# A change to a kernel

A Trainium2 kernel in raw Bass. Each change is traced through the code before it is run; then its result is given, and at the end why.

## The inputs

From the reference program:

~~~python
kernel_name = 'mk_sandwich_d1_jaxref_r8_f96c2a'
~~~

The reference program's inputs, by name, type and shape:

~~~text
L0_attn_x: float32 [1, 2048, 128]
L0_attn_Wq: float32 [128, 128]
L0_attn_bq: float32 [128]
L0_attn_Wk: float32 [128, 128]
L0_attn_bk: float32 [128]
L0_attn_Wv: float32 [128, 128]
L0_attn_bv: float32 [128]
L0_attn_Wo: float32 [128, 128]
L0_attn_bo: float32 [128]
L0_ffn_w1_w: float32 [512, 128]
L0_ffn_w1_s: float32 [512]
L0_ffn_w2_w: float32 [512, 128]
L0_ffn_w2_s: float32 [512]
L0_ffn_h1_w: float32 [512, 512]
L0_ffn_h1_s: float32 [512]
L0_ffn_h2_w: float32 [512, 512]
L0_ffn_h2_s: float32 [512]
L0_ffn_w3_w: float32 [128, 512]
L0_ffn_w3_s: float32 [128]
~~~

## The kernel

This version passes the check below. Parts that the changes do not touch are left out, as marked.

~~~python
import numpy as np
import concourse.bass as bass
from concourse import mybir
from contextlib import ExitStack
T = 2048
C = 128
H = 16
D = C // H
P = 128
HG = 4
G = H // HG
CH = 512
NC = T // CH
TPC = CH // P
F = 512
FT = F // P
PARTS = 3
KR = PARTS * PARTS * D
VW = D + 1
EPS = 1e-5
LOWEST = -3.0e38
ROPE_BASE = 10000.0
COLS = NC * HG * CH
STEPS = sum(TPC * (c + 1) for c in range(NC))
FIRST_STEP = [sum(TPC * (b + 1) for b in range(c)) for c in range(NC)]
# ... lines 26 to 50 stand in the diff
        t[engine] = start + cost
# ... lines 52 to 83 stand in the diff
            dve_due.remove(due)
            dve_task(due[1], due[0])
    if in_loop:
        for c in range(CUT_CHUNK):
# ... lines 88 to 133 stand in the diff
            if not dve_due:
                break
            due = min(dve_due)
            dve_due.remove(due)
            dve_task(due[1], due[0])
            continue
        start, _, kind, item = min(found, key=lambda f: (max(f[0], t["pe"]), f[1]))
        if dve_due and min(dve_due)[0] < start and start > t["pe"]:
            t["pe"] = max(t["pe"], min(dve_due)[0])
            dve_catch_up(t["pe"])
# ... lines 144 to 209 stand in the diff
    ALU, ACT, AX = mybir.AluOpType, mybir.ActivationFunctionType, mybir.AxisListType
    parts_dram = nc.dram_tensor("parts_dram", [2, NC, PARTS, D, H * CH], bf16, kind="Internal").ap()
    ctx = ExitStack()
    with ctx:
        def sb(name, shape, dt=f32):
            return ctx.enter_context(nc.sbuf_tensor(name, shape, dt))
        def sem(name):
            return ctx.enter_context(nc.semaphore(name))
        QA = sb("QA", [P, COLS], bf16)
        KM = sb("KM", [P, COLS], bf16)
        KE = sb("KE", [P, COLS], bf16)
        PR = sb("PR", [P, RING, HG, CH])
        VA = sb("VA", [P, G, T // P, HG, VW])
        VG = sb("VG", [P, T // P, HG, VW])
        X = sb("X", [P, T // P, C])
# ... lines 225 to 229 left out
        pieces3 = sb("pieces3", [P, TPC, PARTS, 2 * C], bf16)
        piecesT = sb("piecesT", [P, 2 * PARTS, CH], bf16)
# ... lines 232 to 238 left out
        identb = sb("identb", [P, P], bf16)
        mask = sb("mask", [P, CH])
        rope = sb("rope", [P, T // P, 2, 2, D // 2])
        junk = sb("junk", [P, 4, CH], bf16)
        mpart = sb("mpart", [P, HG * TPC, NC])
        mx = sb("mx", [P, HG * TPC])
        mres = sb("mres", [P, HG * TPC])
        mneg = sb("mneg", [P, P], bf16)
# ... lines 247 to 259 left out
        def tile2(at):
            return work[:, at:at + TPC * 2 * C].rearrange("p (j n) -> p j n", j=TPC)
        qk, ra, rb, qr, qres = (tile2(n * TPC * 2 * C) for n in range(5))
        w12 = work[:, 0:2 * F].rearrange("p (a n) -> p a n", a=2)
        h1 = work[:, 2 * F:2 * F + FT * F].rearrange("p (k n) -> p k n", k=FT)
        h2 = work[:, 2 * F + FT * F:2 * F + 2 * FT * F].rearrange("p (k n) -> p k n", k=FT)
# ... lines 266 to 272 stand in the diff
        xn_turned, xt_ready, qkv_ready = sem("xn_turned"), sem("xt_ready"), sem("qkv_ready")
        qk_ready, ra_ready, qr_ready = sem("qk_ready"), sem("ra_ready"), sem("qr_ready")
        hi_ready, res_ready, mid_ready = sem("hi_ready"), sem("res_ready"), sem("mid_ready")
        lo_ready, pt_turned, pt_copied = sem("lo_ready"), sem("pt_turned"), sem("pt_copied")
        pt_stored = sem("pt_stored")
        nh_ready = sem("nh_ready")
        q_loaded = [sem(f"q_loaded{c}") for c in range(NC)]
        km_loaded = [sem(f"km_loaded{c}") for c in range(NC)]
        ke_loaded = [sem(f"ke_loaded{c}") for c in range(NC)]
# ... lines 282 to 288 stand in the diff
        o_copied, o_turned = sem("o_copied"), sem("o_turned")
        at_ready, a_turned, aT_ready = sem("at_ready"), sem("a_turned"), sem("aT_ready")
        proj_ready, proj_used = sem("proj_ready"), sem("proj_used")
        x2n_ready, x2n_turned = sem("x2n_ready"), sem("x2n_turned")
        x2t_ready = sem("x2t_ready")
        mlp_loaded = sem("mlp_loaded")
        up_ready, silu_done, up_used = sem("up_ready"), sem("silu_done"), sem("up_used")
        g1_in, g1_done, g2_in, g2_done = sem("g1_in"), sem("g1_done"), sem("g2_in"), sem("g2_done")
        y_ready, y_used, o_ready, o_stored = sem("y_ready"), sem("y_used"), sem("o_ready"), sem("o_stored")
        vstep = sem("vstep")
        alone = sem("alone")
# ... lines 300 to 302 left out
        def _(sp):
            for s in from_base:
                sp.sem_inc(s, BASE)
            sp.dma_start(X[:, :, :], x_in.rearrange("(t p) f -> p t f", p=P)).then_inc(x_loaded, 16)
            sp.dma_start(ident[:, :], ident_in).then_inc(w_loaded, 16)
            sp.dma_start(wqkv[:, :], wqkv_in).then_inc(w_loaded, 16)
            sp.dma_start(bqkv[:, :], bqkv_in.broadcast_to([P, 3 * C])).then_inc(w_loaded, 16)
            sp.dma_start(rope[:, :, :, :, :].rearrange("p t a b f -> p (t a b f)"), rope_in).then_inc(w_loaded, 16)
            sp.dma_start(mask[:, :], mask_in).then_inc(c_loaded, 16)
            sp.dma_start(wo[:, :], wo_in).then_inc(c_loaded, 16)
            sp.dma_start(bo[:, :], bo_in.broadcast_to([P, C])).then_inc(c_loaded, 16)
            sp.dma_start(s3[:, :], s3_in.broadcast_to([P, C])).then_inc(c_loaded, 16)
            sp.dma_start(scales[:, :, :].rearrange("p a m -> p (a m)"), scales_in).then_inc(c_loaded, 16)
            sp.dma_start(KE[KR:KR + PARTS, :], ones_in).then_inc(ones_loaded, 16)
            def load_q(g, c):
                for a in range(PARTS):
                    q = parts_dram[0, c, a, :, bass.ds(g * HG * CH, HG * CH)]
                    sp.dma_start(QA[a * PARTS * D:(a + 1) * PARTS * D, c * HG * CH:(c + 1) * HG * CH],
                                 q.unsqueeze(0).broadcast_to([PARTS, D, HG * CH])).then_inc(q_loaded[c], 16)
            def load_k(dst, loaded, g, c):
                for a in range(PARTS):
# ... lines 324 to 331 stand in the diff
            for c in range(NC):
                sp.wait_ge(pt_copied, TPC * (c + 1) + BASE)
                for i in range(2 * PARTS):
                    sp.dma_start(parts_dram[i // PARTS, c, i % PARTS].rearrange("d (h s) -> h d s", h=H),
                                 piecesT[:, i, :]).then_inc(pt_stored, 16)
                sp.wait_ge(pt_stored, 96 * (c + 1) + BASE)
                load_q(0, c)
                load_k(KM, km_loaded, 0, c)
                load_k(KE, ke_loaded, 0, c)
            sp.dma_start(w12[:, :, :].rearrange("p a n -> p (a n)"), w12_in).then_inc(mlp_loaded, 16)
            sp.dma_start(h1, h1_in.rearrange("(k p) n -> p k n", p=P)).then_inc(mlp_loaded, 16)
            sp.dma_start(h2, h2_in.rearrange("(k p) n -> p k n", p=P)).then_inc(mlp_loaded, 16)
            sp.dma_start(w3, w3_in.rearrange("(k p) n -> p k n", p=P)).then_inc(mlp_loaded, 16)
# ... lines 345 to 351 stand in the diff
                        load_q(g + dg, c)
                    elif kind == "ke":
                        sp.wait_ge(st_ready, 2 * (STEPS * (g + dg - 1) + FIRST_STEP[NC - 1] + TPC * (c + 1)))
# ... lines 355 to 361 stand in the diff
            with sp.Fori(0, G - 1) as g:
                stretch(g, LOOP["sp"])
            stretch(G - 1, [item for item in END["sp"] if item[0] == "neg"])
            with sp.Fori(0, NC) as c:
                sp.wait_ge(o_ready, c + 1)
                sp.dma_start(out_dram[bass.ds(c * CH, CH), :].rearrange("(j p) f -> p j f", p=P),
                             ob[:, :, :]).then_inc(o_stored, 16)
            sp.wait_ge(o_stored, 16 * NC + BASE)
        @block.tensor
        def _(pe):
            pe.wait_ge(w_loaded, 64)
            pe.wait_ge(idb_ready, 1)
            with pe.Fori(0, NC) as c:
                pe.wait_ge(xn_ready, c + 1)
                for j in range(TPC):
                    last = nc.tensor.transpose(PS[:, MAXB, j * P:(j + 1) * P], XN[:, j, :], ident[:, :])
                last.then_inc(xn_turned, 1)
                pe.wait_ge(xt_ready, c + 1)
                for j in range(TPC):
                    pe.wait_ge(qk_ready, TPC * c + BASE)
                    nc.tensor.matmul(PS[:, j, 0:3 * C], XT[:, j * P:(j + 1) * P], wqkv[:, :],
                                     start=True, stop=True).then_inc(qkv_ready, 1)
                for j in range(TPC):
                    pe.wait_ge(lo_ready, TPC * c + j + 1 + BASE)
                    if j >= 2:
# ... lines 387 to 428 stand in the diff
                            pe.wait_ge(negs_loaded[c], 16 * (grp + 1) + BASE)
                            pe.wait_ge(ke_loaded[c], 48 * (grp + 1))
                            if c == 0:
                                pe.wait_ge(ones_loaded, 16)
                        n = 2 * (FIRST_STEP[c] + kt) + h // 2
                        if h % 2 == 0 and not (isinstance(grp, int) and grp == 0 and n < 2):
                            pe.wait_ge(exp_done, 2 * STEPS * grp + n - 1)
                        k0 = (kt // TPC * HG + h) * CH + kt % TPC * P
                        q0 = (c * HG + h) * CH + off
                        last = nc.tensor.matmul(PS[:, h, off:CH], KE[0:KR + PARTS, k0:k0 + P],
                                                QA[0:KR + PARTS, q0:q0 + CH - off], start=True, stop=True)
# ... lines 440 to 446 stand in the diff
                        else:
                            pe.wait_ge(exp_done, 2 * (STEPS * grp + step + 1))
                        if kt == 0 and c == 0:
# ... lines 450 to 479 stand in the diff
                                                    wo[:, :], start=True, stop=True)
# ... lines 481 to 495 stand in the diff
                for m in range(FT):
                    if m >= 2:
                        pe.wait_ge(up_used, FT * c + m - 1 + BASE)
                    else:
                        pe.wait_ge(g2_done, FT * c + BASE)
                    for a in range(2):
                        last = nc.tensor.matmul(PS[:, 2 * (m % 2) + a, :], w12[:, a, m * P:(m + 1) * P],
# ... lines 503 to 505 left out
                for k in range(FT):
                    pe.wait_ge(up_used, FT * c + k + 1 + BASE)
                    for m in range(FT):
                        last = nc.tensor.matmul(PS[:, 4 + m, :], h1[:, k, m * P:(m + 1) * P], hA[:, k, :],
# ... lines 510 to 512 left out
                for k in range(FT):
                    pe.wait_ge(g1_done, FT * c + k + 1)
                    for m in range(FT):
                        last = nc.tensor.matmul(PS[:, m, :], h2[:, k, m * P:(m + 1) * P], hB[:, k, :],
# ... lines 517 to 519 left out
                for k in range(FT):
                    pe.wait_ge(g2_done, FT * c + k + 1 + BASE)
                    for j in range(TPC):
                        last = nc.tensor.matmul(PS[:, 4 + j, 0:C], hC[:, k, j * P:(j + 1) * P], w3[:, k, :],
# ... lines 524 to 526 left out
        def _(act):
            with act.Fori(0, NC) as c:
                act.wait_ge(xn_turned, c + 1 + BASE)
                act.wait_ge(qkv_ready, TPC * c + BASE)
                nc.scalar.activation(XT[:, :], PS[:, MAXB, :], ACT.Copy).then_inc(xt_ready, 1)
# ... lines 532 to 534 left out
                    nc.scalar.activation(pieces3[:, j, 0, :], qr[:, j, :], ACT.Copy).then_inc(hi_ready, 1)
                for j in range(TPC):
                    act.wait_ge(res_ready, TPC * c + j + 1)
                    nc.scalar.activation(pieces3[:, j, 1, :], qres[:, j, :], ACT.Copy).then_inc(mid_ready, 1)
# ... lines 539 to 545 stand in the diff
                for item in items:
                    c, grp = item[2], g + item[1]
                    if item[0] == "exp":
                        _, _, _, kt, off, pr = item
                        step = FIRST_STEP[c] + kt
                        if pr == 0 and not (isinstance(grp, int) and grp == 0 and step < RING):
                            act.wait_ge(pv_done, STEPS * grp + step - RING + 1)
                        act.wait_ge(st_ready, 2 * (STEPS * grp + step) + pr + 1)
                        nc.scalar.activation(PR[:, step % RING, 2 * pr:2 * pr + 2, off:CH],
                                             PS[:, 2 * pr:2 * pr + 2, off:CH], ACT.Exp).then_inc(exp_done, 1)
                    else:
                        act.wait_ge(pv_done, STEPS * grp + FIRST_STEP[c] + TPC * (c + 1))
                        if not (isinstance(grp, int) and grp == 0 and c == 0):
                            act.wait_ge(o_turned, NC * grp + c)
                        nc.scalar.activation(OT[:, :], PS[:, OB, :], ACT.Copy).then_inc(o_copied, 1)
            stretch(0, START["act"])
            with act.Fori(0, G - 1) as g:
                stretch(g, LOOP["act"])
            stretch(G - 1, END["act"])
            with act.Fori(0, NC) as c:
                for m in range(FT):
# ... lines 567 to 571 left out
                    nc.scalar.activation(silu[:, m % 2, :], PS[:, 2 * (m % 2), :], ACT.Silu,
                                         scale=scales[:, 0, m:m + 1]).then_inc(silu_done, 1)
                for m in range(FT):
                    act.wait_ge(g1_in, FT * c + m + 1)
                    nc.scalar.activation(hB[:, m, :], PS[:, 4 + m, :], ACT.Gelu,
                                         scale=scales[:, 2, m:m + 1]).then_inc(g1_done, 1)
                for m in range(FT):
                    act.wait_ge(g2_in, FT * c + m + 1)
                    nc.scalar.activation(hC[:, m, :], PS[:, m, :], ACT.Gelu,
                                         scale=scales[:, 3, m:m + 1]).then_inc(g2_done, 1)
        @block.gpsimd
        def _(pool):
# ... lines 584 to 602 left out
            def stretch(g, items):
                for item in items:
                    c, grp = item[2], g + item[1]
                    if item[0] == "rsqrt":
                        rsqrt(NC + 2 * c + item[3] + 1)
                    else:
                        _, _, _, kt, off = item
                        step = FIRST_STEP[c] + kt
                        pool.wait_ge(exp_done, 2 * (STEPS * grp + step + 1))
                        pool.sem_inc(alone, 1)
                        diag = PR[:, step % RING, :, off:off + P]
                        nc.gpsimd.affine_select(out=diag, in_=diag, compare_op=ALU.is_ge, fill=0.0, base=0,
                                                pattern=[[0, HG], [1, P]],
                                                channel_multiplier=-1).then_inc(masked, 1)
            stretch(0, START["pool"])
            with pool.Fori(0, G - 1) as g:
                stretch(g, LOOP["pool"])
            stretch(G - 1, END["pool"])
# ... lines 621 to 623 left out
        def _(dve):
# ... lines 625 to 629 left out
            def norm_stats(src, n):
# ... lines 631 to 633 left out
                dve.sem_inc(alone, 1)
# ... lines 635 to 642 left out
            nc.vector.memset(VA[:, :, :, :, D:VW].rearrange("p g t h v -> p (g t h) v"), 1.0)
            dve.wait_ge(w_loaded, 64)
            nc.vector.tensor_copy(identb[:, :], ident[:, :]).then_inc(idb_ready, 1)
            dve.wait_ge(x_loaded, 16)
            LINKS_P = 2 + TPC
            with dve.Fori(0, NC) as c:
                base[0], count[0] = LINKS_P * c, 0
                norm_stats(lambda j: X[:, bass.ds(TPC * c + j, 1), :].rearrange("p t f -> p (t f)"), c + 1)
                dve.wait_ge(xn_turned, c + BASE)
                for j in range(TPC):
                    last = normed(XN[:, j, :], X[:, bass.ds(TPC * c + j, 1), :].rearrange("p t f -> p (t f)"), j)
                last.then_inc(xn_ready, 1)
                for j in range(TPC):
                    dve.wait_ge(qkv_ready, TPC * c + j + 1 + BASE)
                    v = VA[:, :, bass.ds(TPC * c + j, 1), :, 0:D].rearrange("p g t h d -> p g (t h) d")
                    nc.vector.tensor_tensor(v, PS[:, j, 2 * C:3 * C].rearrange("p (g h d) -> p g h d", g=G, d=D),
                                            bqkv[:, 2 * C:3 * C].rearrange("p (g h d) -> p g h d", g=G, d=D), ALU.add)
                    nc.vector.tensor_tensor(qk[:, j, :], PS[:, j, 0:2 * C], bqkv[:, 0:2 * C],
# ... lines 661 to 678 left out
            nc.vector.memset(mneg[:, :], 0.0)
            dve.wait_ge(c_loaded, 80)
            dve.wait_ge(pt_copied, NC * TPC + BASE)
            nc.vector.memset(PS[:, OB, :], 0.0).then_inc(o_clear, 1)
            def stretch(g, items, links):
                base[0], count[0] = links, 0
                for item in items:
                    kind, c = item[0], item[2]
# ... lines 687 to 706 stand in the diff
                        link(nc.vector.scalar_tensor_tensor(out=mres[:, :], in0=mx[:, :], scalar=-1.0, in1=hi,
                                                            op0=ALU.mult, op1=ALU.subtract))
# ... lines 709 to 724 stand in the diff
                        nc.vector.tensor_tensor(dst.rearrange("p j (h d) -> p j h d", d=D), o[:, :, :, 0:D],
                                                r.broadcast_to([P, TPC, HG, D]), ALU.mult).then_inc(at_ready, 1)
                    elif kind == "a_copy":
                        dve.wait_ge(a_turned, c + 1)
                        nc.vector.tensor_copy(aT[:, :], PS[:, MISC, :]).then_inc(aT_ready, 1)
                    elif kind == "ln":
                        dve.wait_ge(proj_ready, c + 1)
                        y = PS[:, MISC, :].rearrange("p (j f) -> p j f", j=TPC)
                        bias = bo[:, :].unsqueeze(1).broadcast_to([P, TPC, C])
                        nc.vector.tensor_tensor(yb[:, :, :], y, bias, ALU.add).then_inc(proj_used, 1)
                        dve.wait_ge(proj_used, c + 1)
# ... lines 736 to 741 left out
                        xc = X[:, TPC * c:TPC * (c + 1), :]
                        link(nc.vector.tensor_tensor(xc, xc, yn[:, :, :], ALU.add))
                        norm_stats(lambda j: X[:, TPC * c + j, :], NC + 2 * c + 2)
                        for j in range(TPC):
                            last = normed(yn[:, j, :], X[:, TPC * c + j, :], j)
                        last.then_inc(x2n_ready, 1)
                    elif kind == "x_copy":
                        dve.wait_ge(x2n_turned, c + 1)
                        nc.vector.tensor_copy(X2T[:, c * CH:(c + 1) * CH], PS[:, MISC, :]).then_inc(x2t_ready, 1)
            def copy_values(grp):
                if not (isinstance(grp, int) and grp == 0):
                    dve.wait_ge(pv_done, STEPS * grp)
                vg = VA[:, bass.ds(grp, 1), :, :, :].rearrange("p g t h v -> p (g t h v)")
                nc.vector.tensor_copy(VG[:, :, :, :].rearrange("p t h v -> p (t h v)"), vg).then_inc(vg_ready, 1)
            def links_in(items):
                return sum({"neg_split": 4, "o_norm": 1}.get(item[0], 0) for item in items)
            copy_values(0)
            before, per = LINKS_P * NC + links_in(START["dve"]), links_in(LOOP["dve"])
            stretch(0, START["dve"], LINKS_P * NC)
            with dve.Fori(0, G - 1) as g:
                stretch(g, LOOP["dve"], before + per * g)
            stretch(G - 1, END["dve"], before + per * (G - 1))
            start = base[0] + count[0]
            LINKS_M = 3
            with dve.Fori(0, NC) as c:
                base[0], count[0] = start + LINKS_M * c, 0
                for m in range(FT):
                    dve.wait_ge(silu_done, FT * c + m + 1)
                    nc.vector.scalar_tensor_tensor(out=hA[:, m, :], in0=PS[:, 2 * (m % 2) + 1, :],
# ... lines 771 to 773 left out
                nc.vector.tensor_tensor(yb[:, :, :], PS[:, 4:8, 0:C],
# ... lines 775 to 782 left out
                nc.vector.tensor_tensor(ob[:, :, :], X[:, bass.ds(TPC * c, TPC), :], yn[:, :, :],
# ... lines 784 to 791 left out
def kernel(L0_attn_x, L0_attn_Wq, L0_attn_bq, L0_attn_Wk, L0_attn_bk, L0_attn_Wv, L0_attn_bv, L0_attn_Wo,
# ... lines 793 to 802 left out
    arrays = {
# ... lines 804 to 818 left out
        "ones": np.ones((PARTS, COLS), ml_dtypes.bfloat16),
    }
    nc = bacc.Bacc("TRN2", target_bir_lowering=False, num_devices=1)
    args = [nc.dram_tensor(f"in_{n}", a.shape, mybir.dt.from_np(a.dtype), kind="ExternalInput").ap()
# ... lines 823 to 827 left out
~~~

## The check

Each version is built for the chip and then run in the instruction-level simulator with its race detector on. The run must end, and the outputs must be finite and agree with the reference within bounds. A version can fail by a data race, a semaphore race, a deadlock, NaN or inf, wrong values, a read of memory that it has not written, or a refusal by the build. The simulator fills memory that was never written with NaN and refuses most reads of bytes that still belong to an earlier tile. The race detector takes semaphore waits and drains, with what follows from them, as order. Queue order serves between TensorE's matmuls and transposes, except in the row-tile case below; on another engine it does not order a compute instruction's write after an earlier compute instruction's read, whatever the distance. It also counts as data races, when nothing orders them, two engines on one PSUM bank and 32-partition quadrant, reads included; two matmuls from different row tiles of one tiling mode into one bank and quadrant; and two Pool instructions in which different Q7 cores both read or both write the same 16 partitions, the cores being counted from each operand's start partition. A wait on an engine's compute instruction covers its earlier compute instructions. Most reads of SBUF or PSUM bytes last written under another tensor's name are refused, padding included.

## Change 1, to the kernel above

~~~diff
--- before.py
+++ after.py
@@ -26,25 +26,42 @@
 FIRST_PIECE = [sum(HG * TPC * (b + 1) for b in range(c)) for c in range(NC)]
 PIECES = sum(HG * TPC * (c + 1) for c in range(NC))
 RING = 4
+NEG_AT = 2
+RINGED = PIECES + NC
+MAXBANKS = 3
 BASE = 1
-CUT_CHUNK, CUT_PIECE = 2, FIRST_PIECE[3] + 28
+CUT_CHUNK = 2
 LAG = 2
-PACE = 4
+PACE = 0
 def steps_of(dg, chunks):
     return [(dg, c, kt, max(0, kt - TPC * c) * P) for c in chunks for kt in range(TPC * (c + 1))]
-def pieces_of(dg, first, last):
-    every = [(dg, c, h, qt, kc) for c in range(NC) for kc in range(c + 1) for h in range(HG)
-             for qt in range(TPC)]
-    return every[first:last]
-def order(carried, steps, pieces, mlp_input=False):
+def piece_at(c, kc, h, qt):
+    n = (kc * HG + h) * TPC + qt
+    return FIRST_PIECE[c] + c + n + (1 if n >= NEG_AT else 0)
+def neg_at(c):
+    return FIRST_PIECE[c + 1] + c + 1 + NEG_AT if c < NC - 1 else RINGED
+def passed_before(grp, at):
+    if isinstance(grp, int) and grp == 0 and at <= NEG_AT:
+        return at
+    return RINGED * grp + at - 1
+CUT_AT = piece_at(NC - 1, 1, HG // 2, 2)
+def passages(dg, first, last):
+    every = {piece_at(c, kc, h, qt): (dg, c, h, qt, kc) for c in range(NC) for kc in range(c + 1)
+             for h in range(HG) for qt in range(TPC)}
+    every.update({neg_at(c): (dg, c) for c in range(NC - 1)})
+    every[NEG_AT] = (dg - 1, NC - 1)
+    return [every[n] for n in range(first, min(last, RINGED))]
+def order(carried, steps, ring, mlp_input=False):
     steps, in_loop = carried + steps, steps[-1][0] == 1
     pv_steps = steps if mlp_input else steps[:-LAG]
-    hop, width = 0.2, lambda p: CH if p[4] < p[1] else (p[3] + 1) * P
+    hop = 0.19
     lists = {"pe": [], "act": [], "dve": [], "pool": [], "sp": []}
     t = {"pe": 0.0, "act": 0.0, "dve": 0.0}
     small, dve_due, sp_due = [], [], []
-    exp_end, pv_end, piece_end, loaded = {n: 0.0 for n in range(2 * len(carried))}, {}, [], {}
-    state = {"st": HG * len(carried), "pv": 0, "half": 0, "piece": 0, "o_free": 0.0, "vg": 0.0, "misc": 0.0, "rows": None}
+    exp_end, pv_end, used = {n: 0.0 for n in range(2 * len(carried))}, {}, []
+    loaded, negated = {}, {}
+    st, pv, at = HG * len(carried), 0, 0
+    free = {"o": 0.0, "vg": 0.0, "rows": 0.0}
     finished = [(0.0, c) for c in range(CUT_CHUNK - 1)] if mlp_input else []
     def on(engine, item, ready, cost):
         start = max(t[engine], ready)
@@ -52,32 +69,21 @@
         lists[engine].append(item)
         return t[engine]
     def dve_task(item, ready):
-        kind, dg, c = item[0], item[1], item[2]
-        cost = {"neg_copy": 0.2, "o_norm": 0.5, "vg": 0.4, "a_copy": 0.6, "ln": 4.5, "x_copy": 0.6}[kind]
+        kind, dg, c = item
+        cost = {"o_norm": 0.5, "vg": 0.4, "a_copy": 0.6, "ln": 4.5, "x_copy": 0.6}[kind]
         end = on("dve", item, ready, cost)
         if kind == "vg":
-            state["vg"] = end + hop
-            return
-        state["misc"] = end + hop
-        if kind == "neg_copy":
-            loaded["neg", dg, c] = end + 2.5
-            sp_due.append((end, ("neg", dg, c)))
-        elif kind == "o_norm" and mlp_input:
+            free["vg"] = end + hop
+        elif kind == "o_norm":
+            free["o"] = end + hop
             finished.append((end + hop, c))
-            next_rows()
         elif kind == "a_copy":
             small.append((end + hop, ("a_proj", dg, c)))
         elif kind == "ln":
             lists["pool"] += [("rsqrt", dg, c, n) for n in range(2)]
             small.append((end + hop, ("x_turn", dg, c)))
         elif kind == "x_copy":
-            state["rows"] = None
-            next_rows()
-    def next_rows():
-        if state["rows"] is None and finished:
-            ready, c = finished.pop(0)
-            state["rows"] = c
-            small.append((ready, ("a_turn", 0, c)))
+            free["rows"] = end + hop
     def dve_catch_up(now):
         while dve_due and min(dve_due)[0] <= max(now, t["dve"]):
             due = min(dve_due)
@@ -88,46 +94,50 @@
             sp_due.append((0.0, ("q", 1, c)))
             loaded["q", 1, c] = 3.0 * (c + 1)
         for c in range(NC):
-            if FIRST_PIECE[NC - 1] + HG * TPC * (c + 1) <= CUT_PIECE:
+            if piece_at(NC - 1, c, HG - 1, TPC - 1) < CUT_AT:
                 sp_due.append((0.0, ("km", 1, c)))
                 loaded["km", 1, c] = 9.0
-    next_rows()
     while True:
         dve_catch_up(t["pe"])
+        if mlp_input and finished and free["rows"] is not None and at == len(ring):
+            ready, c = finished.pop(0)
+            small.append((max(ready, free["rows"], used[-1] + hop), ("a_turn", 0, c)))
+            free["rows"] = None
         found = []
-        if small and state["misc"] is not None:
+        if small:
             ready, item = min(small)
-            found.append((max(ready, state["misc"]), 0, "small", item))
-        if state["piece"] < len(pieces):
-            n = state["piece"]
-            p = pieces[n]
-            ready = piece_end[n - 2] + hop if n >= 2 else 0.0
-            ready = max(ready, loaded.get(("q", p[0], p[1]), 0.0), loaded.get(("km", p[0], p[4]), 0.0))
-            ahead = n - (state["st"] - HG * len(carried))
-            hungry = t["dve"] < t["pe"] + 0.7
-            rank = 1 if (hungry and ahead < PACE) or ahead < -PACE else 4
-            found.append((ready, rank, "piece", p))
-        if state["st"] < HG * len(steps):
-            i, h = divmod(state["st"], HG)
-            if i < state["pv"] + RING:
+            found.append((ready, 0, "small", item))
+        if at < len(ring):
+            ready = used[at - MAXBANKS] + hop if at >= MAXBANKS else 0.0
+            if len(ring[at]) == 2:
+                found.append((max(ready, negated.get(ring[at], 0.0)), 1, "neg_turn", ring[at]))
+            else:
+                dg, c, h, qt, kc = ring[at]
+                ready = max(ready, loaded.get(("q", dg, c), 0.0), loaded.get(("km", dg, kc), 0.0))
+                ahead = at - (st - HG * len(carried))
+                waiting = sum(u > t["pe"] for u in used[-MAXBANKS:])
+                rank = 1 if (waiting < 2 and ahead < PACE) or ahead < PACE - 4 else 4
+                found.append((ready, rank, "piece", ring[at]))
+        if st < HG * len(steps):
+            i, h = divmod(st, HG)
+            if i < pv + RING:
                 s = steps[i]
-                ready = exp_end[state["st"] // 2 - 2] + hop if state["st"] >= HG else 0.0
+                ready = exp_end[st // 2 - 2] + hop if st >= HG else 0.0
                 if s[2] == 0:
                     ready = max(ready, loaded.get(("neg", s[0], s[1]), 0.0), loaded.get(("ke", s[0], s[1]), 0.0))
-                    if ("neg", s[0], s[1]) not in loaded and any(p[:2] == s[:2] for p in pieces):
+                    if ("neg", s[0], s[1]) not in loaded and any(p[:2] == s[:2] for p in ring):
                         ready = None
                 if ready is not None:
                     found.append((ready, 2 if t["act"] < t["pe"] + 1.2 else 3.5, "st", (s, h)))
-        if state["pv"] < len(pv_steps) and 2 * state["pv"] + 1 in exp_end:
-            i = state["pv"]
-            s = pv_steps[i]
-            ready = exp_end[2 * i + 1] + hop + (1.3 if s[2] >= TPC * s[1] else 0.0)
+        if pv < len(pv_steps) and 2 * pv + 1 in exp_end:
+            s = pv_steps[pv]
+            ready = exp_end[2 * pv + 1] + hop + (1.3 if s[2] >= TPC * s[1] else 0.0)
             if s[2] == 0:
                 first = s[1] == 0
-                if state["o_free"] is None or (first and state["vg"] is None):
+                if free["o"] is None or (first and free["vg"] is None):
                     ready = None
                 else:
-                    ready = max(ready, state["o_free"], state["vg"] if first else 0.0)
+                    ready = max(ready, free["o"], free["vg"] if first else 0.0)
             if ready is not None:
                 found.append((ready, 3, "pv", s))
         if not found:
@@ -144,66 +154,66 @@
             continue
         if kind == "small":
             small.remove(min(small))
-            end = on("pe", item, start, 0.25 if item[0] == "neg_turn" else 0.9)
-            state["misc"] = None
-            follow = {"neg_turn": "neg_copy", "o_turn": "o_norm", "a_turn": "a_copy", "a_proj": "ln",
-                      "x_turn": "x_copy"}[item[0]]
+            end = on("pe", item, start, 0.45)
+            follow = {"o_turn": "o_norm", "a_turn": "a_copy", "a_proj": "ln", "x_turn": "x_copy"}[item[0]]
             dve_due.append((end + hop, (follow,) + item[1:]))
+        elif kind == "neg_turn":
+            at += 1
+            end = on("pe", ("neg_turn",) + item, start, 0.06)
+            used.append(on("dve", ("neg_copy",) + item, end + hop, 0.13))
+            loaded[("neg",) + item] = used[-1] + 2.5
+            sp_due.append((used[-1], ("neg",) + item))
         elif kind == "piece":
-            end = on("pe", ("piece",) + item, start, 0.003 + 0.213 * width(item) / CH)
-            state["piece"] += 1
-            piece_end.append(on("dve", ("piece",) + item, end + hop, 0.07 + 0.00104 * width(item)))
-            if in_loop and item[:4] == (0, NC - 1, HG - 1, TPC - 1):
-                sp_due.append((end, ("km", item[0] + 1, item[4])))
-                loaded["km", item[0] + 1, item[4]] = end + 3.0
-            if item[2:] == (HG - 1, TPC - 1, item[1]):
-                done = on("dve", ("neg_split",) + item[:2], 0.0, 0.8)
-                small.append((done + hop, ("neg_turn",) + item[:2]))
+            dg, c, h, qt, kc = item
+            at += 1
+            width = CH if kc < c else (qt + 1) * P
+            end = on("pe", ("piece",) + item, start, 0.003 + 0.213 * width / CH)
+            used.append(on("dve", ("piece",) + item, end + hop, 0.07 + 0.00104 * width))
+            if (h, qt) == (HG - 1, TPC - 1):
+                if kc == c:
+                    negated[dg, c] = on("dve", ("neg_split", dg, c), 0.0, 0.8) + hop
+                if in_loop and dg == 0 and c == NC - 1:
+                    sp_due.append((end, ("km", 1, kc)))
+                    loaded["km", 1, kc] = end + 3.0
         elif kind == "st":
             s, h = item
-            n = state["st"] // 2
+            n = st // 2
             cols = CH - s[3]
             end = on("pe", ("st",) + s + (h,), start, 0.003 + 0.213 * cols / CH)
-            state["st"] += 1
+            st += 1
             if h % 2 == 1:
-                i = n // 2
-                slot_free = pv_end[i - RING] + hop if i >= RING else 0.0
+                slot_free = pv_end[n // 2 - RING] + hop if n // 2 >= RING else 0.0
                 exp_end[n] = on("act", ("exp",) + s + (h // 2,), max(end + hop, slot_free), 0.05 + 0.00167 * cols)
             if h == HG - 1:
-                if s[2] >= TPC * s[1]:
+                dg, c, kt, _ = s
+                if kt >= TPC * c:
                     lists["pool"].append(("mask",) + s)
-                if s[2] == TPC * (s[1] + 1) - 1 and s[1] >= CUT_CHUNK:
-                    sp_due.append((end, ("q", s[0] + 1, s[1])))
-                    loaded["q", s[0] + 1, s[1]] = end + 3.0
-                if s[1] == NC - 1 and s[2] % TPC == TPC - 1:
-                    sp_due.append((end, ("ke", s[0] + 1, s[2] // TPC)))
-                    loaded["ke", s[0] + 1, s[2] // TPC] = end + 3.0
+                if kt == TPC * (c + 1) - 1 and c >= CUT_CHUNK:
+                    sp_due.append((end, ("q", dg + 1, c)))
+                    loaded["q", dg + 1, c] = end + 3.0
+                if c == NC - 1 and kt % TPC == TPC - 1:
+                    sp_due.append((end, ("ke", dg + 1, kt // TPC)))
+                    loaded["ke", dg + 1, kt // TPC] = end + 3.0
         else:
-            i, half = state["pv"], state["half"]
-            first, last = item[3], CH
-            if item[2] > 0 and first < CH // 2:
-                first, last = (first, CH // 2) if half == 0 else (CH // 2, CH)
-            end = on("pe", ("pv",) + item + (first, last), start, 0.06 + 0.00167 * (last - first))
-            if last < CH:
-                state["half"] = 1
-                continue
-            pv_end[i] = end
-            state["half"] = 0
-            state["pv"] += 1
-            if item[2] == TPC * (item[1] + 1) - 1:
-                done = on("act", ("o_copy",) + item[:2], pv_end[i] + hop, 0.5)
-                state["o_free"] = done + hop
-                small.append((done + hop, ("o_turn",) + item[:2]))
-                if item[1] == NC - 1 and not mlp_input:
-                    state["vg"] = None
-                    dve_due.append((pv_end[i] + hop, ("vg", item[0] + 1, 0)))
+            dg, c, kt, off = item
+            pv_end[pv] = on("pe", ("pv",) + item, start, 0.06 + 0.00167 * (CH - off))
+            if kt == 0:
+                free["o"] = None
+            if kt == TPC * (c + 1) - 1:
+                done = on("act", ("o_copy", dg, c), pv_end[pv] + hop, 0.5)
+                small.append((done + hop, ("o_turn", dg, c)))
+                if c == NC - 1 and not mlp_input:
+                    free["vg"] = None
+                    dve_due.append((pv_end[pv] + hop, ("vg", dg + 1, 0)))
+            pv += 1
     lists["sp"] = [item for _, item in sorted(sp_due)]
     return lists
 FIRST_HALF = steps_of(0, range(CUT_CHUNK))
-START = order([], FIRST_HALF, pieces_of(0, 0, CUT_PIECE))
+START = order([], FIRST_HALF, [e for e in passages(0, 0, CUT_AT) if e[0] == 0])
 LOOP = order(FIRST_HALF[-LAG:], steps_of(0, range(CUT_CHUNK, NC)) + steps_of(1, range(CUT_CHUNK)),
-             pieces_of(0, CUT_PIECE, PIECES) + pieces_of(1, 0, CUT_PIECE))
-END = order(FIRST_HALF[-LAG:], steps_of(0, range(CUT_CHUNK, NC)), pieces_of(0, CUT_PIECE, PIECES), True)
+             passages(0, CUT_AT, RINGED) + passages(1, 0, CUT_AT))
+END = order(FIRST_HALF[-LAG:], steps_of(0, range(CUT_CHUNK, NC)), passages(0, CUT_AT, RINGED)
+            + [(0, NC - 1)], True)
 def attention_mlp_kernel(nc, x_in, wqkv_in, bqkv_in, wo_in, bo_in, w12_in, h1_in, h2_in, w3_in,
                          scales_in, s3_in, ident_in, mask_in, rope_in, ones_in, out_dram):
     f32, bf16 = mybir.dt.float32, mybir.dt.bfloat16
@@ -266,7 +276,7 @@
         w3 = work[:, 2 * F + 2 * FT * F:].rearrange("p (k n) -> p k n", k=FT)
         hA, hB, hC = PR[:, 0], PR[:, 1], PR[:, 2]
         PS = ctx.enter_context(nc.psum_tensor("PS", [P, 8, CH], f32))
-        MAXB, OB, MISC = 4, 6, 7
+        MAXB, OB, MISC = 4, 7, 6
         x_loaded, w_loaded, c_loaded = sem("x_loaded"), sem("w_loaded"), sem("c_loaded")
         idb_ready = sem("idb_ready")
         var_ready, rstd_ready, xn_ready = sem("var_ready"), sem("rstd_ready"), sem("xn_ready")
@@ -282,7 +292,7 @@
         negs_loaded = [sem(f"negs_loaded{c}") for c in range(NC)]
         ones_loaded = sem("ones_loaded")
         ps_ready, ps_used = sem("piece_ready"), sem("piece_used")
-        neg_ready, neg_turned, neg_rows = sem("neg_ready"), sem("neg_turned"), sem("neg_rows")
+        neg_ready = sem("neg_ready")
         o_clear = sem("o_clear")
         st_ready, exp_done, masked = sem("scores_ready"), sem("exp_done"), sem("masked")
         vg_ready, pv_done = sem("vg_ready"), sem("pv_done")
@@ -324,8 +334,9 @@
                     k = parts_dram[1, c, :, :, bass.ds(g * HG * CH, HG * CH)]
                     sp.dma_start(dst[a * PARTS * D:(a + 1) * PARTS * D, c * HG * CH:(c + 1) * HG * CH],
                                  k).then_inc(loaded[c], 16)
-            def load_negs(c, n):
-                sp.wait_ge(neg_rows, n)
+            def load_negs(g, c):
+                sp.wait_ge(ps_used, passed_before(g, neg_at(c)) + 1)
+                sp.sem_inc(alone, 1)
                 rows = QA[KR:KR + PARTS, c * HG * CH:(c + 1) * HG * CH]
                 sp.dma_start(rows.rearrange("p (a s) -> p a s", s=P),
                              mT[0:PARTS * HG * TPC, c, :]).then_inc(negs_loaded[c], 16)
@@ -345,7 +356,7 @@
             def stretch(g, items):
                 for kind, dg, c in items:
                     if kind == "neg":
-                        load_negs(c, NC * (g + dg) + c + 1)
+                        load_negs(g + dg, c)
                     elif kind == "q":
                         sp.wait_ge(st_ready, 2 * (STEPS * (g + dg - 1) + FIRST_STEP[c] + TPC * (c + 1)))
                         sp.sem_inc(alone, 1)
@@ -355,7 +366,8 @@
                         sp.sem_inc(alone, 1)
                         load_k(KE, ke_loaded, g + dg, c)
                     elif kind == "km":
-                        sp.wait_ge(ps_ready, PIECES * (g + dg - 1) + FIRST_PIECE[NC - 1] + HG * TPC * (c + 1))
+                        last = passed_before(g + dg - 1, piece_at(NC - 1, c, HG - 1, TPC - 1))
+                        sp.wait_ge(ps_ready, last + 1)
                         sp.sem_inc(alone, 1)
                         load_k(KM, km_loaded, g + dg, c)
             stretch(0, START["sp"])
@@ -387,42 +399,39 @@
                         pe.wait_ge(pt_copied, TPC * c + j - 1 + BASE)
                     else:
                         pe.wait_ge(pt_copied, TPC * c + BASE)
-                    bank = PS[:, OB + j % 2, :].bitcast(bf16)
+                    bank = PS[:, MISC + j % 2, :].bitcast(bf16)
                     for i in range(2 * PARTS):
                         a = i // PARTS
                         last = nc.tensor.transpose(bank[:, i * P:(i + 1) * P],
                                                    pieces3[:, j, i % PARTS, a * C:(a + 1) * C], identb[:, :])
                     last.then_inc(pt_turned, 1)
-            readers = []
-            def misc_free(reader):
-                for r in readers:
-                    pe.wait_ge(*r)
-                readers[:] = [reader]
-            def stretch(g, items, negs, outs):
-                readers[:] = [r for r in ((neg_rows, negs), (at_ready, outs)) if not (isinstance(r[1], int)
-                                                                                   and r[1] == 0)]
+            def ring_free(grp, at):
+                if at >= MAXBANKS:
+                    pe.wait_ge(ps_used, passed_before(grp, at - MAXBANKS) + 1)
+                elif not (isinstance(grp, int) and grp == 0):
+                    pe.wait_ge(ps_used, passed_before(grp, 0))
+            def stretch(g, items):
                 for item in items:
                     kind, c = item[0], item[2]
                     grp = g + item[1]
                     if kind == "piece":
                         _, _, _, h, qt, kc = item
-                        at = FIRST_PIECE[c] + (kc * HG + h) * TPC + qt
+                        at = piece_at(c, kc, h, qt)
                         if (h, qt, kc) == (0, 0, 0):
                             pe.wait_ge(q_loaded[c], 48 * (grp + 1))
                         if (h, qt, kc) == (0, 0, c):
                             pe.wait_ge(km_loaded[c], 48 * (grp + 1))
-                        if not (isinstance(grp, int) and grp == 0 and at < 2):
-                            pe.wait_ge(ps_used, PIECES * grp + at - 1)
+                        ring_free(grp, at)
                         width = CH if kc < c else (qt + 1) * P
                         q0, k0 = (c * HG + h) * CH + qt * P, (kc * HG + h) * CH
-                        nc.tensor.matmul(PS[:, MAXB + at % 2, 0:width], QA[0:KR, q0:q0 + P],
+                        nc.tensor.matmul(PS[:, MAXB + at % MAXBANKS, 0:width], QA[0:KR, q0:q0 + P],
                                          KM[0:KR, k0:k0 + width], start=True, stop=True).then_inc(ps_ready, 1)
                     elif kind == "neg_turn":
-                        n = NC * grp + c + 1
-                        pe.wait_ge(neg_ready, n)
-                        misc_free((neg_rows, n))
-                        nc.tensor.transpose(PS[:, MISC, :].bitcast(bf16)[:, 0:P], mneg[:, :],
-                                            identb[:, :]).then_inc(neg_turned, 1)
+                        pe.wait_ge(neg_ready, NC * grp + c + 1)
+                        ring_free(grp, neg_at(c))
+                        pe.sem_inc(alone, 1)
+                        nc.tensor.transpose(PS[:, MAXB + neg_at(c) % MAXBANKS, :].bitcast(bf16)[:, 0:P],
+                                            mneg[:, :], identb[:, :]).then_inc(ps_ready, 1)
                     elif kind == "st":
                         _, _, _, kt, off, h = item
                         if kt == 0 and h == 0:
@@ -440,7 +449,7 @@
                         if h % 2 == 1:
                             last.then_inc(st_ready, 1)
                     elif kind == "pv":
-                        _, _, _, kt, off, first, last_col = item
+                        _, _, _, kt, off = item
                         step = FIRST_STEP[c] + kt
                         if kt >= TPC * c:
                             pe.wait_ge(masked, NC * TPC * grp + TPC * c + kt - TPC * c + 1)
@@ -450,30 +459,30 @@
                             pe.wait_ge(vg_ready, grp + 1)
                             pe.wait_ge(o_clear, 1)
                         if kt == 0 and not (isinstance(grp, int) and grp == 0 and c == 0):
-                            pe.wait_ge(o_copied, NC * grp + c)
+                            pe.wait_ge(at_ready, NC * grp + c)
                         for h in range(HG):
-                            last = nc.tensor.matmul(PS[32 * h:32 * h + VW, OB, first:last_col], VG[:, kt, h, :],
-                                                    PR[:, step % RING, h, first:last_col], start=(kt == 0),
+                            last = nc.tensor.matmul(PS[32 * h:32 * h + VW, OB, off:CH], VG[:, kt, h, :],
+                                                    PR[:, step % RING, h, off:CH], start=(kt == 0),
                                                     stop=(kt == TPC * (c + 1) - 1))
-                        if last_col == CH:
-                            last.then_inc(pv_done, 1)
+                        last.then_inc(pv_done, 1)
                     elif kind == "o_turn":
                         pe.wait_ge(o_copied, NC * grp + c + 1)
-                        misc_free((at_ready, NC * grp + c + 1))
                         for j in range(TPC):
-                            last = nc.tensor.transpose(PS[:, MISC, j * P:(j + 1) * P],
+                            last = nc.tensor.transpose(PS[:, OB, j * P:(j + 1) * P],
                                                        OT[:, j * P:(j + 1) * P], ident[:, :])
                         last.then_inc(o_turned, 1)
                     elif kind == "a_turn":
                         pe.wait_ge(at_ready, NC * (G - 1) + c + 1)
-                        misc_free((aT_ready, c + 1))
+                        if c == 0:
+                            pe.wait_ge(ps_used, passed_before(G - 1, RINGED) + 1)
+                        else:
+                            pe.wait_ge(x2t_ready, c)
                         for j in range(TPC):
                             last = nc.tensor.transpose(PS[:, MISC, j * P:(j + 1) * P],
                                                        AT[:, TPC * c + j, :], ident[:, :])
                         last.then_inc(a_turned, 1)
                     elif kind == "a_proj":
                         pe.wait_ge(aT_ready, c + 1)
-                        misc_free((proj_used, c + 1))
                         pe.wait_ge(c_loaded, 80)
                         for j in range(TPC):
                             last = nc.tensor.matmul(PS[:, MISC, j * P:(j + 1) * P], aT[:, j * P:(j + 1) * P],
@@ -481,15 +490,13 @@
                         last.then_inc(proj_ready, 1)
                     elif kind == "x_turn":
                         pe.wait_ge(x2n_ready, c + 1)
-                        misc_free((x2t_ready, c + 1))
                         for j in range(TPC):
                             last = nc.tensor.transpose(PS[:, MISC, j * P:(j + 1) * P], yn[:, j, :], ident[:, :])
                         last.then_inc(x2n_turned, 1)
-            negs, outs = (sum(i[0] == k for i in START["pe"]) for k in ("neg_turn", "o_turn"))
-            stretch(0, START["pe"], 0, 0)
+            stretch(0, START["pe"])
             with pe.Fori(0, G - 1) as g:
-                stretch(g, LOOP["pe"], NC * g + negs, NC * g + outs)
-            stretch(G - 1, END["pe"], NC * (G - 1) + negs, NC * (G - 1) + outs)
+                stretch(g, LOOP["pe"])
+            stretch(G - 1, END["pe"])
             pe.wait_ge(mlp_loaded, 64)
             pe.wait_ge(x2t_ready, NC)
             with pe.Fori(0, NC) as c:
@@ -539,7 +546,7 @@
                 act.wait_ge(pt_stored, 96 * c + BASE)
                 for j in range(TPC):
                     act.wait_ge(pt_turned, TPC * c + j + 1 + BASE)
-                    bank = PS[:, OB + j % 2, :].bitcast(bf16)[:, 0:2 * PARTS * P]
+                    bank = PS[:, MISC + j % 2, :].bitcast(bf16)[:, 0:2 * PARTS * P]
                     nc.scalar.activation(piecesT[:, :, j * P:(j + 1) * P],
                                          bank.rearrange("p (i s) -> p i s", s=P), ACT.Copy).then_inc(pt_copied, 1)
             def stretch(g, items):
@@ -687,20 +694,20 @@
                     grp = g + item[1]
                     if kind == "piece":
                         _, _, _, h, qt, kc = item
-                        at = FIRST_PIECE[c] + (kc * HG + h) * TPC + qt
+                        at = piece_at(c, kc, h, qt)
                         row = h * TPC + qt
-                        dve.wait_ge(ps_ready, PIECES * grp + at + 1)
+                        dve.wait_ge(ps_ready, passed_before(grp, at) + 1)
                         if kc < c:
-                            nc.vector.tensor_reduce(mpart[:, row, kc:kc + 1], PS[:, MAXB + at % 2, :], AX.X,
+                            nc.vector.tensor_reduce(mpart[:, row, kc:kc + 1], PS[:, MAXB + at % MAXBANKS, :], AX.X,
                                                     ALU.max).then_inc(ps_used, 1)
                         else:
                             dve.sem_inc(alone, 1)
                             width = (qt + 1) * P
-                            nc.vector.tensor_tensor_reduce(junk[:, qt, 0:width], PS[:, MAXB + at % 2, 0:width],
+                            nc.vector.tensor_tensor_reduce(junk[:, qt, 0:width], PS[:, MAXB + at % MAXBANKS, 0:width],
                                                            mask[:, CH - width:CH], 1.0, LOWEST, ALU.add, ALU.max,
                                                            mpart[:, row, kc:kc + 1]).then_inc(ps_used, 1)
                     elif kind == "neg_split":
-                        dve.wait_ge(ps_used, PIECES * grp + FIRST_PIECE[c] + HG * TPC * (c + 1))
+                        dve.wait_ge(ps_used, passed_before(grp, piece_at(c, c, HG - 1, TPC - 1)) + 1)
                         hi, mid, lo = (mneg[:, a * HG * TPC:(a + 1) * HG * TPC] for a in range(PARTS))
                         link(nc.vector.tensor_reduce(mx[:, :], mpart[:, :, 0:c + 1], AX.X, ALU.max))
                         link(nc.vector.tensor_scalar(hi, mx[:, :], -1.0, None, ALU.mult))
@@ -709,16 +716,17 @@
                         link(nc.vector.tensor_copy(mid, mres[:, :]))
                         nc.vector.tensor_tensor(lo, mres[:, :], mid, ALU.subtract).then_inc(neg_ready, 1)
                     elif kind == "neg_copy":
-                        dve.wait_ge(neg_turned, NC * grp + c + 1)
+                        at = neg_at(c)
+                        dve.wait_ge(ps_ready, passed_before(grp, at) + 1)
                         dve.wait_ge(negs_loaded[c], 16 * grp + BASE)
                         nc.vector.tensor_copy(mT[0:PARTS * HG * TPC, c, :],
-                                              PS[0:PARTS * HG * TPC, MISC, :].bitcast(bf16)[:, 0:P]
-                                              ).then_inc(neg_rows, 1)
+                                              PS[0:PARTS * HG * TPC, MAXB + at % MAXBANKS, :].bitcast(bf16)[:, 0:P]
+                                              ).then_inc(ps_used, 1)
                     elif kind == "vg":
                         copy_values(grp)
                     elif kind == "o_norm":
                         dve.wait_ge(o_turned, NC * grp + c + 1)
-                        o = PS[:, MISC, :].rearrange("p (j h v) -> p j h v", j=TPC, h=HG)
+                        o = PS[:, OB, :].rearrange("p (j h v) -> p j h v", j=TPC, h=HG)
                         r = rec[:, :].rearrange("p (j h v) -> p j h v", j=TPC, h=HG)
                         link(nc.vector.reciprocal(r, o[:, :, :, D:VW]))
                         dst = AT[:, TPC * c:TPC * (c + 1), bass.ds(grp * HG * D, HG * D)]
~~~

### Trace

1. The diff, hunk by hunk.
 - Constants: `NEG_AT = 2`, `RINGED = PIECES + NC`, `MAXBANKS = 3`, and `piece_at`, `neg_at`, `passed_before`, `passages`. The maxima pieces and the neg transposes now share one ring of three banks, counted on `ps_ready`/`ps_used`.
 - `order`: neg_turn and neg_copy follow ring position; pv steps are no longer split in halves; START, LOOP and END are rebuilt.
 - `MAXB, OB, MISC = 4, 7, 6`: the ring takes banks 4, 5, 6; OB moves to 7; MISC shares bank 6.
 - Semaphores `neg_turned` and `neg_rows` go.
 - sp: `load_negs` waits on `ps_used`; the km reload waits on `ps_ready` with new counts.
 - pe: prologue transposes use MISC + j % 2 (banks 6, 7); `ring_free` replaces `misc_free`; o_turn writes OB; pv waits on `at_ready`; a_turn waits on `ps_used` or `x2t_ready`.
 - act: the prologue bank name changes.
 - dve: piece, neg_split, neg_copy and o_norm take new counts and banks.

2. Position arithmetic. FIRST_PIECE is 0, 16, 48, 96; PIECES is 160; RINGED is 164. Chunk 0 pieces sit at 0, 1, 3..16. Chunk 1 starts at 17, 18, then 20, and `neg_at(0)` = 16+1+2 = 19. `neg_at(1)` = 52 lies between 51 and 53, and `neg_at(2)` = 101 between 100 and 102. The last piece is 96+3+63+1 = 163. Position 2 of each group belongs to the previous group's chunk 3: `every[NEG_AT] = (dg - 1, NC - 1)`. That fills 0..163 with 164 entries, less one in group 0.

3. `passed_before`. Group 0 lacks position 2, so it has 163 entries, and before position `at` of group grp there are 163 + 164(grp-1) + at = 164grp + at - 1. This agrees with the code; for group 0 and at <= 2 it returns `at`, also right. Piece 163 of group 0 is the 163rd increment, and position 0 of group 1 the 164th. The formula closes for pieces.

4. START's neg. Chunk 0 has its transpose at 19. neg_copy waits for `ps_ready` >= 18+1 = 19. Pieces 0, 1, 3..16 give 16, 17 and 18 give 18, and the transpose is the 19th. It writes bank 4 + 19%3 = 5, whose former user, 16, is held by `ring_free`: `passed_before(0, 16) + 1` = 16. Closed.

5. Does bank 6 start clean after the prologue? The first ring use is piece 5 (5%3 = 2). It waits for `ps_used` >= `passed_before(0, 2) + 1` = 3. DVE reaches its first ring item only after `dve.wait_ge(pt_copied, NC * TPC + BASE)`, so the ACT reads of banks 6 and 7 are finished. The OB memset on bank 7 stands after the same wait, and pv waits on `o_clear`. Closed.

6. Does o_turn in OB collide with pv? The transpose waits on `o_copied`. The DVE reads OB and ends with `at_ready`, and the next chunk's kt == 0 waits `at_ready` >= NC*grp + c. PE program order covers the transpose against later matmuls. Within one chunk the pv matmuls all run through columns off:CH with start only at kt == 0, where off is 0. Closed.

7. The group seam. Position 0 of the next group uses bank 4 after 162 used bank 4 (162%3 = 0). `ring_free` with at < 3 waits for `passed_before(grp, 0)`, the whole earlier group. Position 1 takes the same wait. Position 5 of the next group waits for `passed_before(g+1, 2) + 1` = 164g+166, so that expression counts the position-2 neg as increment 164g+166. Closed for pieces.

8. Where does chunk 3's neg sit, and which count does it use? LOOP's ring is `passages(0, CUT_AT, RINGED) + passages(1, 0, CUT_AT)`. Its tail runs 163, then next-group positions 0 and 1, then (0, 3), because `at` only advances in ring order. So on PE the `ps_ready` increments are:
 - piece 163: 164g+163
 - next 0: 164g+164
 - next 1: 164g+165
 - neg transpose: 164g+166

 But `neg_at(NC-1)` returns `RINGED` = 164, not 166, and the items carry dg = 0, so grp = g.

9. The neg_copy wait in LOOP: `dve.wait_ge(ps_ready, passed_before(grp, at) + 1)` = 164g+163+1 = 164g+164. With g = 0 that is 164, the increment of next-group piece 0, while the transpose is number 166. DVE has already waited for 165 at next-group piece 1, which precedes neg_copy in its list (`used.append(on("dve", ...))` runs in ring order). The wait therefore adds nothing.

10. Can another wait order it? neg_copy also waits `negs_loaded[c]` >= 16*grp + BASE, the previous group's row load, unrelated to this transpose. The DVE's `neg_ready` increment orders the transpose after neg_split, not the copy after the transpose. The `ps_ready` wait of position 3, which would cover 166, comes only after neg_copy.

11. Do the two touch the same bytes? The transpose writes bank `MAXB + neg_at(c) % MAXBANKS`, 164%3 = 2, bank 6. The copy reads bank 6 by the same formula, partitions 0 to 47 and columns 0:P as bf16. Thus a TensorE write and a VectorE read meet on one bank and quadrant unordered. The Trainium skill's PSUM page says the chip neither arbitrates nor stalls there and raises a collision error; it asks for a semaphore guard by bank and quadrant.

12. Does PE's own wait rescue it? `ring_free(grp, 164)` waits for `passed_before(g, 161) + 1` = 164g+161, the release of piece 161, the previous holder of bank 6. It is right for the write but says nothing about the copy. If the copy ran early, the transpose would be an unordered write after that read, so the pair races both ways.

13. `load_negs` carries the same offset: `ps_used` >= 164g+164 is met by the next group's piece 0, while neg_copy is the 166th user. So the DMA may read `mT[.., 3, :]` before the DVE writes it: a second unordered pair, in SBUF.

14. END appends (0, 3) directly after 163, so there position 164 is true: count 164*3+163+1 = 656 is the transpose itself. a_turn at c == 0 waits for the same 656 on `ps_used`, the neg_copy. END closes; only the G-1 = 3 loop trips carry the mistake.

15. Does anything stop the run earlier? The chunk-3 transpose needs `neg_ready` from neg_split, which DVE runs straight after piece 163 with a met `ps_used` wait. Next-group pieces 0 and 1 need q and km loads whose waits name steps and pieces already issued. No cycle appears, and operands keep legal shapes and memories.

16. Weighing. The START part is ordered. The first LOOP trip reaches chunk 3's neg_copy, whose wait counts two short, leaving a PE write and a DVE read of bank 6 unordered on every schedule; the mT load follows with the same fault. The forecast is a data race found by the detector; wrong row maxima would only come behind it.

Verdict before the run: it fails with a data race (chance of passing: 3 in 100).

### Result

The version deadlocked.

~~~text
DeadlockException: Deadlock detected!
simulate(): machine quiescent with 23 timeline(s) still parked — deadlock:
  Core 0: PE waits for DVE, DVE waits for PE.
  The program has branches, so an instruction said to be still to come may never run.
  Core 0: PE is stuck at I-937 (Matmult, kernel.py:464): at_ready (Sem149) is 1 and must be >= 2. DVE I-4637 (TensorTensor, kernel.py:733) would add 1, but comes 7 instructions after I-4621, where DVE is stuck; 6 more instructions would add to it.
  Core 0: DVE is stuck at I-4621 (TensorReduce, kernel.py:701): piece_ready (Sem138) is 132 and must be >= 133. PE I-852 (Matmult, kernel.py:427) adds 1 on each pass of its loop, and PE is stuck in that loop at I-937; 202 more instructions would add to it.
  Core 0: ACT is stuck at I-3080 (Activation, kernel.py:561): scores_ready (
~~~

## Trying a fix

PE holds at `at_ready` 1, needing 2: `NC * grp + c` is 2 for group 0, chunk 2, so chunk 1's o_norm is missing. DVE waits for `ps_ready` 133, position 133, which PE issues after that pv; o_norm follows in DVE's list. The message is cut at ACT. The rewritten `order` starts `free["o"]` at 0.0 and clears it only at `kt == 0`. LOOP and END carry chunk 1's last two steps, so nothing holds chunk 2's first pv until o_norm is placed. The bank must start occupied when steps are carried; dropping the `at_ready` wait would expose DVE's read. Behind it, steps 8, 9 and 13 found a count two short; `passed_before` is where `neg_copy` and `load_negs` both get it, while END needs the old value.

~~~diff
--- before.py
+++ after.py
@@ -44,4 +44,6 @@
     if isinstance(grp, int) and grp == 0 and at <= NEG_AT:
         return at
+    if at == RINGED and not (isinstance(grp, int) and grp == G - 1):
+        at = RINGED + NEG_AT
     return RINGED * grp + at - 1
 CUT_AT = piece_at(NC - 1, 1, HG // 2, 2)
@@ -62,5 +64,5 @@
     loaded, negated = {}, {}
     st, pv, at = HG * len(carried), 0, 0
-    free = {"o": 0.0, "vg": 0.0, "rows": 0.0}
+    free = {"o": None if carried else 0.0, "vg": 0.0, "rows": 0.0}
     finished = [(0.0, c) for c in range(CUT_CHUNK - 1)] if mlp_input else []
     def on(engine, item, ready, cost):
~~~

With None at the start, the carried pv steps still go out, since their kt is not 0; chunk 2's pv then follows o_norm in the emitted order. In LOOP, chunk 3's copy and row load now wait for 164g+166, the transpose's own increment and its release; END keeps 656, and the bank stays 6. The risk is that the lists are rebuilt and a race further on may appear, but the other seams recount correctly. Chance of passing: 77 in 100.

The patched version passed the check.

The run confirms that the schedule now ends with no race reported and correct values; the patched version was not run on a chip. The second hunk, on `free`, cures the hang by placing chunk 2's pv after the o_norm whose read it must await, and gives up nothing the change set out to do. The first, in `passed_before`, supplies the true count in LOOP, but no run tested either hunk alone.

## Why change 1 failed

The rule comes from the code: PE runs its list in order, so a wait must not depend on an instruction behind it there. The old kernel waited `o_copied`, which ACT supplies from pv already issued. The second fault has its own rule: a wait must count the producer's increment in the order in which the list issues it. A chip would hang too; the Trainium skill's page on debugging hangs names unsatisfiable semaphore waits as a cause.

The trace in hindsight. Step 6 closed too soon. Its waits do keep the bytes of OB in order, but it said "PE program order covers the transpose against later matmuls", assuming that o_turn and o_norm are placed before the next chunk's kt 0 pv. That order is made by `order`, which step 1 listed and no step ran from its initial state. `free = {"o": 0.0, ...}` beside `if kt == 0:` showed the opening. Step 15's "No cycle appears" looked only at the ring and loads, so it was false.

Steps 8, 9 and 13 recount correctly: in LOOP chunk 3's neg is increment 164g+166 while its waits ask for 164g+164. By the printed code that is a second fault, which the patched version also mends; no run showed it, because PE stopped before position 133, well before that transpose. Step 16's "The first LOOP trip reaches chunk 3's neg_copy" was therefore false, and ranking the race first followed from missing the hang.

To carry over. When a wait is moved to a signal that itself depends on work of the waiting engine, run the generator of the lists from its initial state, with carried-over work, and check that every instruction of the waiting engine that the signal needs, also through what stands before the producer in its own list, is placed before the wait.
